# A change to a kernel

A Trainium2 kernel in Tile for eight cores. Each change is traced through the code before it is run; then its result is given, and at the end why.

## The inputs

From the reference program:

~~~python
kernel_name = 'mk_adaln_d1_jaxref_r4_85f897'
~~~

The reference program's inputs, by name, type and shape, before any split over the cores:

~~~text
L0_attn_x: bfloat16 [1, 2048, 1024]
L0_attn_Wq: bfloat16 [1024, 1024]
L0_attn_Wk: bfloat16 [1024, 256]
L0_attn_Wv: bfloat16 [1024, 256]
L0_attn_Wo: bfloat16 [1024, 1024]
L0_ffn_route_w: bfloat16 [8, 1024]
L0_ffn_A: bfloat16 [8, 16, 1024]
L0_ffn_Bw: bfloat16 [8, 1024, 16]
L0_c: bfloat16 [1, 1024]
L0_wmod: bfloat16 [1024, 6144]
~~~

## The kernel

This version passes the check below.

~~~python
from contextlib import ExitStack
import numpy as np
import concourse.bass as bass
from concourse import mybir
F32 = mybir.dt.float32
BF = mybir.dt.bfloat16
FP16 = mybir.dt.float16
U32 = mybir.dt.uint32
ACT = mybir.ActivationFunctionType
ALU = mybir.AluOpType
AX = mybir.AxisListType
ET = mybir.EngineType
PSUM = bass.MemoryType.PSUM
GROUPS = [list(range(8))]
MESH = ("core_a", "core_b", "hbm")
SCALE = 1.0 / float(np.sqrt(32.0))
STAND = 3.3 / (0.7978845608 * 32.0)
NC = 8
CT = 256
TK = 32
def input_shard_spec():
    return {
        "L0_attn_Wq": (None, MESH),
        "L0_attn_Wk": (None, MESH),
        "L0_attn_Wv": (None, MESH),
    }
def _tables():
    import ml_dtypes
    bf = ml_dtypes.bfloat16
    inv = (1.0 / 500000.0 ** (np.arange(0, 32, 2, dtype=np.float32) / 32)).astype(np.float32)
    fr = np.outer(np.arange(2048, dtype=np.float32), inv).astype(np.float32)
    c, s = np.cos(fr), np.sin(fr)
    cc = np.concatenate([c, c], 1).reshape(16, 128, 32).transpose(1, 0, 2)
    ss = np.concatenate([s, s], 1).reshape(16, 128, 32).transpose(1, 0, 2)
    rope = np.stack([cc, ss], 2).reshape(128, 16 * 2 * 32).astype(np.float16)
    eye = np.eye(128, dtype=np.float32)
    i = np.arange(128)
    pm = 0.25 * np.concatenate([i[:, None] // 4 == i[None, :] // 4, i[:, None] % 32 == i[None, :] % 32], 1)
    pm = np.ascontiguousarray(pm).astype(np.float32)
    iota = np.tile(np.arange(8, dtype=np.float32), (128, 1))
    f32c = np.ascontiguousarray(np.concatenate([eye, iota], 1)).astype(np.float32)
    km = np.where(i[None, :] < i[:, None], -1e30, 0.0)
    bfc = np.concatenate([km, eye, km.T], 1).astype(bf)
    return dict(rope=rope, pm=pm, f32c=f32c, bfc=bfc, eyeh=eye.astype(np.float16))
def kernel(tc, ins, outs):
    nc = tc.nc
    tb = {k: nc.inline_tensor(v, name="k_" + k) for k, v in _tables().items()}
    with ExitStack() as st:
        _body(tc, nc, ins, outs[0], tb, st)
def _after(tc, inst, dep):
    tc.add_manual_dep(inst.ins, dep.ins.name, mybir.DependencyInfo(
        mybir.DependencyClass.Sync, mybir.DependencyReason.DATA), reason="order")
def _body(tc, nc, ins, out, tb, st):
    x = ins["L0_attn_x"]
    cst = st.enter_context(tc.sbuf_pool(name="cst", bufs=1))
    big = st.enter_context(tc.sbuf_pool(name="big", bufs=1))
    wk = st.enter_context(tc.sbuf_pool(name="wk", bufs=3))
    ppool = st.enter_context(tc.sbuf_pool(name="pp", bufs=6))
    ps_s = st.enter_context(tc.tile_pool(name="ps_s", bufs=2, space=PSUM))
    ps_v = st.enter_context(tc.tile_pool(name="ps_v", bufs=1, space=PSUM))
    ps_m = st.enter_context(tc.tile_pool(name="ps_m", bufs=3, space=PSUM))
    def mm(shape, dt, name):
        return ps_m.tile(shape, dt, tag="mm", name=name)
    hold = [0]
    def take():
        while hold[0] >= 2:
            yield -1
        hold[0] += 1
    def free():
        hold[0] -= 1
    startup = ExitStack()
    startup.enter_context(tc.manual_schedule(engines={ET.PE, ET.Activation, ET.DVE, ET.Pool, ET.SP}))
    nc.scalar.preload_act_table_set("natural_log_exp_and_others")
    pid = nc.sync.partition_id()
    cb_ = cst.tile([128, 8], BF, name="c_in")
    nc.scalar.dma_start(out=cb_[:], in_=ins["L0_c"][0, :].rearrange("(p k) -> p k", k=8))
    pmt = cst.tile([128, 2, 128], F32, name="pmt")
    nc.scalar.dma_start(out=pmt[:].rearrange("p a b -> p (a b)"), in_=tb["pm"][:, :])
    idh = cst.tile([128, 128], FP16, name="idh")
    nc.scalar.dma_start(out=idh[:], in_=tb["eyeh"][:, :])
    wm = big.tile([128, 6, 8, 128], BF, name="wm")
    wmv = ins["L0_wmod"].rearrange("(p k) (m c) -> p k m c", k=8, m=6)
    def load_wm(m):
        return nc.sync.dma_start(out=wm[:, m], in_=wmv[:, :, m, bass.ds(pid * 128, 128)])
    xo = big.tile([128, NC, 256], BF, name="xo")
    xv = x[0].rearrange("(c s) (h d) -> h s c d", c=NC, h=4)
    xa = big.tile([128, NC, 256], BF, name="xa")
    xav = x[0].rearrange("(c r t) (h f) -> r (t h) c f", c=NC, r=8, h=4)
    def load_xa(a, b):
        return nc.sync.dma_start(out=xa[:, a:b, :], in_=xav[bass.ds(pid, 1), :, a:b, :].rearrange("o p c f -> (o p) c f"))
    load_xa(0, 1)
    load_wm(1)
    load_wm(0)
    wqkv = big.tile([128, 8, 192], BF, name="wqkv")
    nc.sync.dma_start(out=wqkv[:, :, 0:128], in_=ins["L0_attn_Wq"].rearrange("(k p) n -> p k n", p=128))
    nc.sync.dma_start(out=wqkv[:, :, 128:160], in_=ins["L0_attn_Wk"].rearrange("(k p) n -> p k n", p=128))
    nc.sync.dma_start(out=wqkv[:, :, 160:192], in_=ins["L0_attn_Wv"].rearrange("(k p) n -> p k n", p=128))
    rope = cst.tile([128, 16, 2, 32], FP16, name="rope")
    nc.sync.dma_start(out=rope[:].rearrange("p t a d -> p (t a d)"), in_=tb["rope"][:, :])
    fc = cst.tile([128, 136], F32, name="fc")
    bfc = cst.tile([128, 384], BF, name="bfc")
    nc.sync.dma_start(out=bfc[:], in_=tb["bfc"][:, :])
    def late0(dep):
        _after(tc, load_xa(1, 4), dep)
        _after(tc, nc.sync.dma_start(out=fc[:], in_=tb["f32c"][:, :]), dep)
        _after(tc, load_xa(4, 8), dep)
    eyef, iota8 = fc[:, 0:128], fc[:, 128:136]
    kmask, idb, qmask = bfc[:, 0:128], bfc[:, 128:256], bfc[:, 256:384]
    wo = big.tile([128, 8, 1024], BF, name="wo")
    an = big.tile([128, 1024], BF, name="an")
    rn = big.tile([8, 1024], BF, name="rn")
    bwn = big.tile([128, 8, 8, 16], BF, name="bwn")
    def late1(dep):
        for m in (2, 4, 3, 5):
            _after(tc, load_wm(m), dep)
        _after(tc, nc.sync.dma_start(out=an[:], in_=ins["L0_ffn_A"].rearrange("e r d -> (e r) d")), dep)
        _after(tc, nc.sync.dma_start(out=rn[:], in_=ins["L0_ffn_route_w"][:, :]), dep)
    def late2(dep):
        for h in range(4):
            _after(tc, nc.sync.dma_start(out=xo[32 * h:32 * h + 32, :, :], in_=xv[h, bass.ds(pid * TK, TK), :, :]), dep)
        wov = ins["L0_attn_Wo"].rearrange("(k p) n -> p k n", p=128)
        bwv = ins["L0_ffn_Bw"].rearrange("e (j p) r -> p e j r", p=128)
        for k in range(8):
            _after(tc, nc.sync.dma_start(out=bwn[:, k], in_=bwv[:, k]), dep)
        for k in range(8):
            _after(tc, nc.sync.dma_start(out=wo[:, k], in_=wov[:, k]), dep)
    q4s = [big.tile([128, 2, 4, 64], FP16, name=f"q4_{c}") for c in range(NC)]
    k4s = [big.tile([128, 2, 2, 64], FP16, name=f"k4_{c}") for c in range(NC)]
    V = big.tile([128, 16, 33], BF, name="V")
    ones = cst.tile([128, 128], F32, name="ones")
    onesh = cst.tile([128, 128], FP16, name="onesh")
    half = cst.tile([128, 2], F32, name="half")
    Lst = cst.tile([128, NC, 8], F32, name="Lst")
    nc.gpsimd.memset(half[:, 0:1], -0.5)
    nc.gpsimd.memset(half[:, 1:2], 0.5)
    nc.gpsimd.memset(onesh[:], 0.0)
    nc.gpsimd.memset(onesh[0:1, :], 1.0)
    wb = cst.tile([128, 192], FP16, name="wb")
    nc.gpsimd.memset(wb[:], 0.0)
    ab = cst.tile([128, 144], FP16, name="ab")
    nc.gpsimd.memset(ab[:], 0.0)
    nc.gpsimd.memset(V[:, :, 32:33], 1.0)
    nc.gpsimd.memset(ones[:], 1.0)
    def init_qk(c):
        nc.gpsimd.memset(q4s[c][:, :, :, 32:64], 0.0)
        nc.gpsimd.memset(k4s[c][:, :, :, 32:33], 1.0)
        nc.gpsimd.memset(k4s[c][:, :, :, 33:64], 0.0)
    kT2 = big.tile([128, 2, 2048], FP16, name="kT2")
    nc.vector.memset(kT2[64:128, 0, :], 0.0)
    nc.vector.memset(kT2[0:64, 1, :], 0.0)
    for c in range(NC):
        init_qk(c)
    scs = cst.tile([128, 8, 3], BF, name="scs")
    def silu_c():
        cf = cst.tile([128, 8], F32, name="cf")
        nc.vector.tensor_copy(cf[:], cb_[:])
        ce = cst.tile([128, 8], F32, name="ce")
        nc.scalar.activation(ce[:], cf[:], ACT.Exp, scale=-1.0)
        yield
        nc.vector.tensor_scalar(ce[:], ce[:], 1.0, None, op0=ALU.add)
        nc.vector.reciprocal(ce[:], ce[:])
        nc.vector.tensor_tensor(cf[:], cf[:], ce[:], op=ALU.mult)
        res = cst.tile([128, 8], F32, name="res")
        nc.vector.tensor_copy(scs[:, :, 0], cf[:])
        nc.vector.tensor_tensor(res[:], cf[:], scs[:, :, 0], op=ALU.subtract)
        yield
        nc.vector.tensor_copy(scs[:, :, 1], res[:])
        nc.vector.tensor_tensor(res[:], res[:], scs[:, :, 1], op=ALU.subtract)
        nc.vector.tensor_copy(scs[:, :, 2], res[:])
        yield
    def mods(ms, tag, out_m):
        n = len(ms)
        pm = mm([128, n, 3], F32, "pm" + tag)
        for i, m in enumerate(ms):
            for k in range(8):
                nc.tensor.matmul(pm[:, i, :], lhsT=wm[:, m, k, :], rhs=scs[:, k, :],
                                 start=(k == 0), stop=(k == 7))
        if tag == "a":
            yield
        mod1 = cst.tile([128, n], F32, name="mod1" + tag)
        red = nc.vector.tensor_reduce(mod1[:], pm[:], axis=AX.X, op=ALU.add)
        if tag == "a":
            late0(red)
        mod = cst.tile([128, 8, n], F32, name="mod" + tag)
        with tc.collective(replica_groups=GROUPS, shared_outs=[mod[:]], sems=1, stream="m" + tag) as cc:
            (recv,) = cc.sems
            inc = cc.remote_dma_broadcast_einops(mod[:], mod1[:], remote_sem=recv, repeat="R p f -> S p R f")
            cc.wait_inc(recv, inc, acquire=[mod[:]])
        out_m.update({m: mod[:, :, i] for i, m in enumerate(ms)})
        yield 0
    def ln_stats(srcs, tag, w):
        n = len(srcs)
        st6 = wk.tile([128, n, 6], F32, tag="st6" + tag, name="st6" + tag)
        mv = wk.tile([128, 2, n], F32, tag="mv" + tag, name="mv" + tag)
        for i, src in enumerate(srcs):
            nc.vector.bn_stats(st6[:, i, :], src)
            nc.vector.bn_aggr(mv[:, :, i], st6[:, i, :])
        return mv
    def ln_mean(mv, tag, w):
        n = mv.shape[2]
        pl = mm([128, 2, n], F32, "pl")
        nc.tensor.matmul(pl[:].rearrange("p a n -> p (a n)"), lhsT=pmt[:, w, :], rhs=mv[:].rearrange("p a n -> p (a n)"),
                         start=True, stop=True)
        ms = wk.tile([128, 2, n], F32, tag="ms" + tag, name="ms" + tag)
        nc.vector.tensor_copy(ms[:], pl[:])
        d = wk.tile([128, n], F32, tag="d" + tag, name="d" + tag)
        nc.vector.tensor_tensor(d[:], mv[:, 0, :], ms[:, 0, :], op=ALU.subtract)
        nc.vector.tensor_tensor(d[:], d[:], d[:], op=ALU.mult)
        return ms, d
    def ln_rstd(ms, d, tag, w):
        n = d.shape[1]
        pl2 = mm([128, n], F32, "pl2")
        nc.tensor.matmul(pl2[:], lhsT=pmt[:, w, :], rhs=d[:], start=True, stop=True)
        rs = wk.tile([128, n], F32, tag="rs" + tag, name="rs" + tag)
        nc.vector.scalar_tensor_tensor(rs[:], pl2[:], 1e-5, ms[:, 1, :], op0=ALU.add, op1=ALU.add)
        nc.gpsimd.tensor_tensor(rs[:], rs[:], half[:, 0:1].to_broadcast([128, n]), op=ALU.pow)
        return rs
    def xhat(src, ms, rs, i, tag, eng=None):
        xh = wk.tile([128, 256], FP16, tag="xh" + tag, name="xh" + tag, bufs=8 if tag == "1" else 2)
        (eng or nc.vector).tensor_scalar(xh[:], src, ms[:, 0, i:i + 1], rs[:, i:i + 1], op0=ALU.subtract, op1=ALU.mult)
        return xh
    def xh_transposed(xh, dst, order, act=False):
        pt = mm([128, 2, 128], FP16, "pth")
        for k in range(2):
            nc.tensor.transpose(pt[:, k, :], xh[:, k * 128:(k + 1) * 128], idh[:])
        (nc.scalar.copy if act else nc.vector.tensor_copy)(dst.rearrange("p (h k) t -> p k h t", h=4),
                              pt[:].rearrange("p k (%s) -> p k h t" % order, h=4))
    gathered = set()
    hTg = [big.tile([128, 8, 8, TK], FP16, name=f"hTg{c}") for c in range(NC)]
    hown = [big.tile([128, 8, TK], FP16, name=f"hown{c}") for c in range(NC)]
    def send_h(c):
        g = hTg[c]
        with tc.collective(replica_groups=GROUPS, shared_outs=[g[:]], sems=1, stream=f"h{c % 2}") as cc:
            (recv,) = cc.sems
            inc = cc.remote_dma_broadcast_einops(g[:], hown[c][:], remote_sem=recv, repeat="R p k t -> S p k R t")
            cc.wait_inc(recv, inc, acquire=[g[:]])
        gathered.add(c)
    def ln1(cs, send=True):
        n = len(cs)
        t = "n%d" % n
        st6 = wk.tile([128, n, 6], F32, tag="st6" + t, name="st6" + t)
        mv = wk.tile([128, 2, n], F32, tag="mv" + t, name="mv" + t)
        for i, c in enumerate(cs):
            nc.vector.bn_stats(st6[:, i, :], xa[:, c, :])
            nc.vector.bn_aggr(mv[:, :, i], st6[:, i, :])
            yield 1
        ms, d = ln_mean(mv, t, 0)
        yield 2
        rs = ln_rstd(ms, d, t, 0)
        yield 2
        if cs[0] == 4:
            nb = wk.tile([128, n], F32, tag="nb", name="nb")
            nc.vector.scalar_tensor_tensor(nb[:], ms[:, 0, :], -1.0, rs[:], op0=ALU.mult, op1=ALU.mult)
            xhs = []
            for i, c in enumerate(cs):
                xh = wk.tile([128, 256], FP16, tag="xh1", name="xh1", bufs=8)
                nc.scalar.activation(xh[:], xa[:, c, :], ACT.Identity, scale=rs[:, i:i + 1], bias=nb[:, i:i + 1])
                xhs.append(xh)
                yield 1
        else:
            xhs = [xhat(xa[:, c, :], ms, rs, i, "1") for i, c in enumerate(cs)]
        yield 2
        for i, c in enumerate(cs):
            xh_transposed(xhs[i], hown[c][:], "t h", cs[0] == 4)
            if send:
                send_h(c)
            yield 1
    P = {}
    M2 = {}
    def prep_post():
        def gate(raw, name):
            sg = cst.tile([128, 8], F32, name=name + "_s")
            nc.vector.tensor_scalar(sg[:], raw, 0.0, 2.0, op0=ALU.is_ge, op1=ALU.mult)
            mg = cst.tile([128, 8], F32, name=name + "_m")
            nc.vector.tensor_scalar(mg[:], raw, -1.0, None, op0=ALU.mult)
            nc.vector.tensor_tensor(mg[:], mg[:], raw, op=ALU.max)
            nc.vector.tensor_scalar(mg[:], mg[:], 0.25, None, op0=ALU.max)
            nc.vector.tensor_scalar(sg[:], sg[:], -1.0, None, op0=ALU.add)
            nc.vector.tensor_tensor(mg[:], mg[:], sg[:], op=ALU.mult)
            return mg
        arr = big.tile([128, 8, 136], BF, name="arr")
        pa = mm([128, 8, 128], BF, "pa")
        for k in range(8):
            nc.tensor.transpose(pa[:, k, :], an[:, k * 128:(k + 1) * 128], idb)
        nc.scalar.copy(arr[:, :, 0:128], pa[:])
        yield 1
        pr = mm([128, 8, 8], BF, "pr")
        for k in range(8):
            nc.tensor.transpose(pr[:, k, :], rn[:, k * 128:(k + 1) * 128], idb[0:8, 0:8])
        nc.vector.tensor_copy(arr[:, :, 128:136], pr[:])
        yield 2
        ga = gate(M2[2], "ga")
        gab = big.tile([128, 256], F32, name="gab")
        yield from take()
        pg = mm([128, 256], F32, "pg")
        for h in range(4):
            dg = wk.tile([128, 2, 128], F32, tag="dg", name="dg")
            for k in range(2):
                nc.scalar.activation(dg[:, k, :], eyef, ACT.Copy, scale=ga[:, h * 2 + k:h * 2 + k + 1])
            yield 2
            nc.tensor.matmul(pg[32 * h:32 * h + 32, :], lhsT=ones[:, 0:32], rhs=dg[:].rearrange("p a b -> p (a b)"),
                             start=True, stop=True, tile_position=(0, 32 * h), skip_group_check=True)
        nc.vector.tensor_copy(gab[:], pg[:])
        free()
        yield 1
        cb1 = cst.tile([128, 8], F32, name="cb1")
        nc.vector.tensor_scalar(cb1[:], M2[4], 1.0, None, op0=ALU.add)
        sbh = cst.tile([128, 8], FP16, name="sbh")
        nc.vector.tensor_copy(sbh[:], M2[3])
        ar = big.tile([128, 8, 144], FP16, name="ar")
        rf = wk.tile([128, 8, 8], F32, tag="rf", name="rf")
        nc.vector.tensor_tensor(rf[:], arr[:, :, 128:136], cb1[:].unsqueeze(2).to_broadcast([128, 8, 8]), op=ALU.mult)
        nc.vector.tensor_copy(ar[:, :, 128:136], rf[:])
        nc.vector.tensor_tensor(ar[:, :, 136:144], rf[:], ar[:, :, 128:136], op=ALU.subtract)
        for k in range(8):
            if k % 2:
                nc.scalar.activation(ar[:, k, 0:128], arr[:, k, 0:128], ACT.Copy, scale=cb1[:, k:k + 1])
            else:
                nc.vector.tensor_scalar(ar[:, k, 0:128], arr[:, k, 0:128], cb1[:, k:k + 1], None, op0=ALU.mult)
            if k % 2 == 1:
                yield 1
        yield 1
        pb_ = mm([1, 136], F32, "pbias")
        for k in range(8):
            nc.tensor.matmul(pb_[:], lhsT=sbh[:, k:k + 1], rhs=arr[:, k, :], start=(k == 0), stop=(k == 7))
        abf = cst.tile([1, 136], F32, name="abf")
        nc.vector.tensor_copy(abf[:], pb_[:])
        nc.vector.tensor_copy(ab[0:1, 0:136], abf[:])
        nc.vector.tensor_tensor(ab[0:1, 136:144], abf[:, 128:136], ab[0:1, 128:136], op=ALU.subtract)
        yield 1
        gb = gate(M2[5], "gb")
        bwr = big.tile([128, 8, 8, 16], BF, name="bwr")
        for j in range(8):
            nc.vector.tensor_scalar(bwr[:, j], bwn[:, :, j, :], gb[:, j:j + 1], None, op0=ALU.mult)
            if j % 2 == 1:
                yield 1
        yield 2
        pb = mm([128, 8, 128], BF, "pb")
        for j in range(8):
            nc.tensor.transpose(pb[:, j, :], bwr[:, j].rearrange("p e r -> p (e r)"), idb)
        bwg = big.tile([128, 1024], BF, name="bwg")
        nc.vector.tensor_copy(bwg[:], pb[:].rearrange("p a b -> p (a b)"))
        P.update(gab=gab, ar=ar, ab=ab, bwg=bwg)
        yield 1
    qT = big.tile([128, 2, 2048], FP16, name="qT")
    wf = big.tile([128, 8, 192], FP16, name="wf")
    kap = cst.tile([128, 1], F32, name="kap")
    def fold_wqkv(M):
        ca1 = cst.tile([128, 8], F32, name="ca1")
        nc.vector.tensor_scalar(ca1[:], M[1], 1.0, None, op0=ALU.add)
        sah = cst.tile([128, 8], FP16, name="sah")
        nc.vector.tensor_copy(sah[:], M[0])
        stand_scale()
        for k in (5, 7, 6, 4, 3, 2, 1, 0):
            if k % 3 == 2:
                nc.scalar.activation(wf[:, k, :], wqkv[:, k, :], ACT.Copy, scale=ca1[:, k:k + 1])
            else:
                nc.vector.tensor_scalar(wf[:, k, :], wqkv[:, k, :], ca1[:, k:k + 1], None, op0=ALU.mult)
        yield
        pb = mm([1, 192], F32, "pbq")
        for k in range(8):
            nc.tensor.matmul(pb[:], lhsT=sah[:, k:k + 1], rhs=wqkv[:, k, :], start=(k == 0), stop=(k == 7))
        nc.vector.tensor_copy(wb[0:1, :], pb[:])
    def stand_scale():
        sq = cst.tile([128, 8, 32], F32, name="sq")
        s1 = cst.tile([128, 1], F32, name="s1")
        nc.scalar.activation(sq[:], wqkv[:, :, 128:160], ACT.Square, accum_out=s1[:])
        pk = mm([128, 1], F32, "pkap")
        nc.tensor.matmul(pk[:], lhsT=ones[:], rhs=s1[:], start=True, stop=True)
        nc.vector.tensor_copy(kap[:], pk[:])
        nc.gpsimd.tensor_tensor(kap[:], kap[:], half[:, 1:2], op=ALU.pow)
        nc.gpsimd.tensor_scalar(kap[:], kap[:], -STAND, None, op0=ALU.mult)
    def exact_block0():
        q4, k4 = q4s[0], k4s[0]
        pt = mm([128, 3, 128], FP16, "pt0")
        for p in range(2):
            nc.tensor.transpose(pt[:, p, :], q4[:, 0, 2 * p:2 * p + 2, :].rearrange("p h d -> p (h d)"), idh[:])
        nc.tensor.transpose(pt[:, 2, :], k4[:, 0].rearrange("p j d -> p (j d)"), idh[:])
        qk0 = wk.tile([128, 3, 128], FP16, tag="qk0", name="qk0")
        nc.vector.tensor_copy(qk0[:], pt[:])
        yield 1
        mx = wk.tile([128, 2, 2], F32, tag="mx", name="mx")
        pdd = [mm([128, 2, 128], F32, "s00") for j in range(2)]
        for j in range(2):
            nc.tensor.matmul(pdd[j][:], lhsT=idb, rhs=qmask.unsqueeze(1).to_broadcast([128, 2, 128]),
                             start=True, stop=False, skip_group_check=True)
        for p in range(2):
            for j in range(2):
                nc.tensor.matmul(pdd[j][:, p, :], lhsT=qk0[64 * j:64 * j + 32, p, :],
                                 rhs=qk0[64 * j:64 * j + 32, 2, :], start=False, stop=True,
                                 tile_position=(64 * j, 0), skip_group_check=True)
        yield 1
        for j in range(2):
            nc.vector.tensor_reduce(mx[:, :, j], pdd[j][:], axis=AX.X, op=ALU.max)
        nc.vector.tensor_scalar(q4[:, 0, :, 32], mx[:].rearrange("p a j -> p (a j)"), -1.0, None, op0=ALU.mult)
    first_mm = {}
    def qkv(c):
        q4, k4 = q4s[c], k4s[c]
        yield from take()
        ps = mm([128, 2, 192], F32, "qkv")
        def rope_of(b0, n):
            bs = slice(b0, b0 + n)
            t0 = c * 2 + b0
            A = wk.tile([128, 2, 5, 32], FP16, tag="rA", name="rA")
            B = wk.tile([128, 2, 5, 32], FP16, tag="rB", name="rB")
            src = ps[:, bs, 0:160].rearrange("p b (h d) -> p b h d", d=32)
            nc.vector.tensor_tensor(A[:, bs], src, rope[:, t0:t0 + n, 0, :].unsqueeze(2).to_broadcast([128, n, 5, 32]), op=ALU.mult)
            nc.vector.tensor_tensor(B[:, bs], src, rope[:, t0:t0 + n, 1, :].unsqueeze(2).to_broadcast([128, n, 5, 32]), op=ALU.mult)
            nc.vector.tensor_tensor(q4[:, bs, :, 0:16], A[:, bs, 0:4, 0:16], B[:, bs, 0:4, 16:32], op=ALU.subtract)
            nc.vector.tensor_tensor(q4[:, bs, :, 16:32], A[:, bs, 0:4, 16:32], B[:, bs, 0:4, 0:16], op=ALU.add)
            def kb(t, lo):
                return t[:, bs, 4:5, lo:lo + 16].to_broadcast([128, n, 2, 16])
            nc.vector.tensor_tensor(k4[:, bs, :, 0:16], kb(A, 0), kb(B, 16), op=ALU.subtract)
            nc.vector.tensor_tensor(k4[:, bs, :, 16:32], kb(A, 16), kb(B, 0), op=ALU.add)
            (nc.scalar.copy if c < 4 else nc.vector.tensor_copy)(V[:, t0:t0 + n, 0:32], ps[:, bs, 160:192])
        def stand_of(b0, n):
            l1 = wk.tile([128, 2, 4], F32, tag="l1", name="l1")
            nc.vector.tensor_reduce(l1[:, b0:b0 + n], q4[:, b0:b0 + n, :, 0:32], axis=AX.X, op=ALU.add,
                                    apply_absolute_value=True)
            nc.vector.tensor_scalar(q4[:, b0:b0 + n, :, 32], l1[:, b0:b0 + n], kap[:, 0:1], None, op0=ALU.mult)
        for b in range(2):
            for k in range(8):
                i = nc.tensor.matmul(ps[:, b, :],
                                     lhsT=hTg[c][:, k, 4 * b:4 * b + 4, :].rearrange("p r t -> p (r t)"),
                                     rhs=wf[:, k, :], start=(k == 0), stop=False)
                if c not in first_mm:
                    first_mm[c] = i
                if k % 2 == 1 and k < 7:
                    yield 1
            nc.tensor.matmul(ps[:, b, :], lhsT=onesh[:], rhs=wb[:], start=False, stop=True)
            if c == 0:
                rope_of(b, 1)
                if b == 1:
                    stand_of(1, 1)
                    free()
                    yield 2
                    yield from exact_block0()
                    hold[0] += 1
            elif b == 1:
                rope_of(0, 2)
                stand_of(0, 2)
            if b == 1:
                free()
            yield 1
        yield 4
        pq = mm([128, 3, 256], FP16, "pq")
        for b in range(2):
            for p in range(2):
                nc.tensor.transpose(pq[:, p, b * 128:(b + 1) * 128],
                                    q4[:, b, 2 * p:2 * p + 2, :].rearrange("p h d -> p (h d)"), idh[:])
            nc.tensor.transpose(pq[:, 2, b * 128:(b + 1) * 128], k4[:, b].rearrange("p j d -> p (j d)"), idh[:])
        nc.vector.tensor_copy(kT2[0:64, 0, c * CT:(c + 1) * CT], pq[0:64, 2, :])
        nc.vector.tensor_copy(kT2[64:128, 1, c * CT:(c + 1) * CT], pq[64:128, 2, :])
        (nc.scalar.copy if c < 4 else nc.vector.tensor_copy)(qT[:, :, c * CT:(c + 1) * CT], pq[:, 0:2, :])
        yield 1
    ctx = {}
    cgs = {}
    def emit_S(stp):
        c, kb = stp["k"]
        off = max(0, kb - 2 * c) * 128
        s = ps_s.tile([128, 2, 2, CT], F32, tag="s", name="s")
        diag = kb >= 2 * c
        for j in range(2):
            if diag:
                nc.tensor.matmul(s[:, j, :, off:off + 128], lhsT=idb, rhs=kmask.unsqueeze(1).to_broadcast([128, 2, 128]),
                                 start=True, stop=False, skip_group_check=True)
            nc.tensor.matmul(s[:, j, :, off:], lhsT=kT2[:, j, kb * 128:(kb + 1) * 128],
                             rhs=qT[:, :, c * CT + off:(c + 1) * CT],
                             start=not diag, stop=True, skip_group_check=True)
        Pt = ppool.tile([128, 2, 2, CT], BF, tag="P", name="P")
        nc.scalar.activation(Pt[:, :, :, off:], s[:, :, :, off:], ACT.Exp, scale=SCALE)
        stp["P"] = Pt
    def emit_PV(stp):
        c, kb = stp["k"]
        if kb == 0:
            ctx[c] = ps_v.tile([128, 2, 2, 2, 33], F32, tag="pv", name="pv")
        pv = ctx[c]
        Pt = stp["P"]
        for j in range(2):
            for p in range(2):
                for b in range(max(0, kb - 2 * c), 2):
                    nc.tensor.matmul(pv[:, j, p, b, :], lhsT=Pt[:, j, p, b * 128:(b + 1) * 128], rhs=V[:, kb, :],
                                     start=(kb == 0 and j == 0 and b == 0 and p == 0), stop=(kb == 2 * c + b),
                                     skip_group_check=True)
        if kb < 2 * c + 1:
            return
        ctxn = wk.tile([128, 2, 2, 2, 32], BF, tag="ctxn", name="ctxn")
        L = Lst[:, c, :].rearrange("p (j q b) -> p j q b", j=2, q=2)
        nc.vector.tensor_copy(L, pv[:, :, :, :, 32])
        rc = wk.tile([128, 2, 2, 2], F32, tag="rc", name="rc")
        nc.vector.reciprocal(rc[:], L)
        for j in range(2):
            nc.vector.tensor_tensor(ctxn[:, :, :, j, :].rearrange("t b p d -> t p b d"), pv[:, j, :, :, 0:32],
                                    rc[:, j].unsqueeze(3).to_broadcast([128, 2, 2, 32]), op=ALU.mult)
        ctx[c] = ctxn
    def send_ctx(c):
        ctxn = ctx[c]
        pc = mm([128, CT], BF, "pc")
        for b in range(2):
            nc.tensor.transpose(pc[:, b * 128:(b + 1) * 128], ctxn[:, b].rearrange("p a b d -> p (a b d)"), idb)
        ctxT = wk.tile([128, 8, TK], BF, tag="ctxT", name="ctxT")
        nc.vector.tensor_copy(ctxT[:].rearrange("p s t -> p (s t)"), pc[:])
        cg = big.tile([128, 8, TK], BF, name=f"cg{c}")
        with tc.collective(replica_groups=GROUPS, shared_outs=[cg[:]], sems=1, stream=f"a{c % 2}") as cc:
            (recv,) = cc.sems
            inc = cc.remote_dma_broadcast_einops(cg[:], ctxT[:], remote_sem=recv, rearrange="R p S t -> S p R t")
            cc.wait_inc(recv, inc, acquire=[cg[:]])
        cgs[c] = cg
    def post(c):
        cg = cgs[c]
        gab, ar, ab, bwg = P["gab"], P["ar"], P["ab"], P["bwg"]
        yield from take()
        w = mm([128, 256], F32, "w")
        for r in range(8):
            for n in range(4):
                nc.tensor.matmul(w[32 * n:32 * n + 32, :], lhsT=cg[:, r, :], rhs=wo[:, r, n * 256:(n + 1) * 256],
                                 start=(r == 0), stop=(r == 7), tile_position=(0, 32 * n), skip_group_check=True)
            if r == 3:
                yield 1
        x1 = wk.tile([128, 256], F32, tag="x1", name="x1")
        nc.vector.tensor_tensor(x1[:], w[:], gab[:], op=ALU.mult)
        free()
        (nc.vector if c == NC - 1 else nc.gpsimd).tensor_tensor(x1[:], x1[:], xo[:, c, :], op=ALU.add)
        mv = ln_stats([x1[:]], "2", 1)
        yield 3
        ms, d = ln_mean(mv, "2", 1)
        yield 2
        rs = ln_rstd(ms, d, "2", 1)
        xh = xhat(x1[:], ms, rs, 0, "2")
        yield 3
        h2 = wk.tile([128, 8, TK], FP16, tag="h2", name="h2")
        xh_transposed(xh, h2[:], "h t")
        yield 2
        pr = mm([TK, 144], F32, "pr2")
        for k in range(8):
            nc.tensor.matmul(pr[:], lhsT=h2[:, k, :], rhs=ar[:, k, :], start=(k == 0), stop=False)
        nc.tensor.matmul(pr[:], lhsT=onesh[:, 0:TK], rhs=ab[:], start=False, stop=True)
        lg = wk.tile([TK, 16], F32, tag="lg", name="lg")
        nc.vector.tensor_copy(lg[:, 8:16], pr[:, 136:144])
        nc.vector.tensor_tensor(lg[:, 0:8], pr[:, 128:136], lg[:, 8:16], op=ALU.add)
        m8 = wk.tile([TK, 8], F32, tag="m8", name="m8")
        nc.vector.max(m8[:], lg[:, 0:8])
        i8 = wk.tile([TK, 8], U32, tag="i8", name="i8")
        nc.vector.max_index(i8[:], m8[:], lg[:, 0:8])
        ix = wk.tile([TK, 1], F32, tag="ix", name="ix")
        nc.vector.tensor_copy(ix[:], i8[:, 0:1])
        rw = wk.tile([TK, 8], F32, tag="rw", name="rw")
        nc.vector.tensor_scalar(rw[:], iota8[0:TK], ix[:, 0:1], m8[:, 0:1], op0=ALU.is_equal, op1=ALU.mult)
        wh = wk.tile([TK, 8, 16], BF, tag="wh", name="wh")
        nc.vector.tensor_tensor(wh[:], pr[:, 0:128].rearrange("p (e r) -> p e r", r=16),
                                rw[:].unsqueeze(2).to_broadcast([TK, 8, 16]), op=ALU.mult)
        yield 4
        pw = mm([128, TK], BF, "pw")
        nc.tensor.transpose(pw[:], wh[:].rearrange("p e r -> p (e r)"), idb[0:TK, 0:TK])
        whT = wk.tile([128, TK], BF, tag="whT", name="whT")
        nc.vector.tensor_copy(whT[:], pw[:])
        yield 2
        po = mm([128, 256], F32, "po")
        for n in range(4):
            nc.tensor.matmul(po[32 * n:32 * n + 32, :], lhsT=whT[:], rhs=bwg[:, n * 256:(n + 1) * 256],
                             start=True, stop=True, tile_position=(0, 32 * n), skip_group_check=True)
        x2 = wk.tile([128, 256], BF, tag="x2", name="x2")
        nc.vector.tensor_tensor(x2[:], po[:], x1[:], op=ALU.add)
        og = big.tile([128, 8, 256], BF, name=f"og{c % 4}", tag=f"og{c % 4}")
        with tc.collective(replica_groups=GROUPS, shared_outs=[og[:]], sems=1, stream=f"o{c % 2}") as cc:
            (recv,) = cc.sems
            inc = cc.remote_dma_broadcast_einops(og[:], x2[:], remote_sem=recv, repeat="R p f -> S p R f")
            cc.wait_inc(recv, inc, acquire=[og[:]])
        for h in range(4):
            eng = nc.scalar if (c == NC - 1 and h % 2) else nc.sync
            eng.dma_start(out=out[0, c * CT:(c + 1) * CT, h * 256:(h + 1) * 256].rearrange("(r t) d -> t r d", t=TK),
                          in_=og[32 * h:32 * h + 32])
        yield 1
    def run(*gens):
        for g in gens:
            for _ in g:
                pass
    l0 = ln1([0], send=False)
    l1 = ln1([1, 2, 3], send=False)
    sc = silu_c()
    M1 = {}
    mg = mods((0, 1), "a", M1)
    next(l0)
    next(sc)
    next(l0)
    next(sc)
    next(l0)
    next(sc)
    next(l0)
    next(mg)
    next(mg)
    run(l0)
    send_h(0)
    run(fold_wqkv(M1))
    junk = ps_v.tile([128, 512], F32, tag="pv", name="junk")
    for _ in range(4):
        nc.tensor.matmul(junk[:, 0:384], lhsT=idh[:], rhs=wqkv[:, 0:2, :].rearrange("p a b -> p (a b)"),
                         start=True, stop=True)
    next(l1)
    next(l1)
    next(l1)
    q0 = qkv(0)
    for n in range(40):
        if next(q0, None) is None:
            break
        if n in (3, 5, 7, 8, 9, 10):
            next(l1)
        if n in (8, 9, 10):
            send_h(n - 7)
    run(l1)
    startup.close()
    tc.no_sync_barrier()
    steps = [dict(k=(c, kb)) for c in range(NC) for kb in range(2 * c + 2)]
    tasks = [("l4", lambda: ln1([4, 5, 6, 7])), ("q1", lambda: qkv(1)), ("mb", lambda: mods((2, 4, 3, 5), "b", M2)),
             ("q2", lambda: qkv(2)), ("q3", lambda: qkv(3)), ("q4", lambda: qkv(4)), ("pp", prep_post),
             ("q5", lambda: qkv(5)), ("p0", lambda: post(0)),
             ("p1", lambda: post(1)), ("q6", lambda: qkv(6)), ("p2", lambda: post(2)), ("p3", lambda: post(3)),
             ("q7", lambda: qkv(7)), ("p4", lambda: post(4)), ("p5", lambda: post(5)), ("p6", lambda: post(6))]
    sent = {}
    done = {"q0"}
    active = []
    LA = 2
    pe = [0.0]
    mm0 = nc.tensor.matmul
    def startable(name, i):
        if name[0] == "q":
            return int(name[1:]) in gathered
        if name[0] == "p" and name != "pp":
            return "pp" in done and sent.get(int(name[1:]), 10 ** 6) + 4 <= i
        return True
    def cost():
        return 0
    def advance(a, i):
        try:
            d = next(a[1])
            a[2] = i + abs(d)
            return d
        except StopIteration:
            active.remove(a)
            done.add(a[0])
    def fill(i, budget):
        n = 0
        while n < budget:
            k = 0
            while k < len(tasks) and len(active) < 3:
                if startable(tasks[k][0], i):
                    nm, f = tasks.pop(k)
                    active.append([nm, f(), i])
                else:
                    k += 1
                    if k > 2:
                        break
            a = next((a for a in active if a[2] <= i), None)
            if a is None:
                return
            if advance(a, i) != -1:
                n += 1
    def force(name):
        if name[0] == "q" and int(name[1:]) not in gathered:
            force("l1" if int(name[1:]) < 4 else "l4")
        while name not in done:
            a = next((a for a in active if a[0] == name), None)
            if a is None:
                k = next(k for k, t in enumerate(tasks) if t[0] == name)
                nm, f = tasks.pop(k)
                a = [nm, f(), 0]
                active.append(a)
            blocked = advance(a, 0) == -1
            for o in list(active):
                if o is not a and (blocked or o[0] == "l4"):
                    advance(o, 0)
    late1(first_mm[0])
    fill(0, 1)
    emitted = 0
    for i, s in enumerate(steps):
        c = s["k"][0]
        while emitted < min(len(steps), i + 1 + LA):
            force("q%d" % steps[emitted]["k"][0])
            if steps[emitted]["k"] == (2, 0):
                late2(first_mm[2])
            emit_S(steps[emitted])
            emitted += 1
        look = 3 if c < 2 else 7
        force("q%d" % steps[min(i + look, len(steps) - 1)]["k"][0])
        fill(i, 2)
        emit_PV(s)
        if i + 1 == len(steps) or steps[i + 1]["k"][0] != c:
            send_ctx(c)
            sent[c] = i
    active.insert(0, ["p7", post(NC - 1), 0])
    i = len(steps) + 4
    while active or tasks:
        fill(i, 1)
        for a in list(active):
            if advance(a, i) == -1:
                continue
        i += 1
~~~

## The check

Each version is built for the chip and then run in the instruction-level simulator with its race detector on. The run must end, and the outputs must be finite and agree with the reference within bounds. A version can fail by a data race, a semaphore race, a deadlock, NaN or inf, wrong values, a read of memory that it has not written, or a refusal by the build. The simulator fills memory that was never written with NaN and refuses most reads of bytes that still belong to an earlier tile. Tile gives a tile its slot at its first write; tiles of one tag take their slots in the order in which the code first writes them, while other ready work may be reordered; a deadlock over slots is found when the kernel is built.

## Change 1, to the kernel above

~~~diff
--- before.py
+++ after.py
@@ -39,8 +39,15 @@
     pm = np.ascontiguousarray(pm).astype(np.float32)
     iota = np.tile(np.arange(8, dtype=np.float32), (128, 1))
     f32c = np.ascontiguousarray(np.concatenate([eye, iota], 1)).astype(np.float32)
-    km = np.where(i[None, :] < i[:, None], -1e30, 0.0)
-    bfc = np.concatenate([km, eye, km.T], 1).astype(bf)
+    qm = np.where(i[None, :] > i[:, None], -1e30, 0.0)
+    dm = np.zeros((128, 4, 128), np.float32)
+    for j in range(2):
+        for t in range(64):
+            dm[64 * j + t, 0, t] = 1.0
+            dm[64 * j + t, 1, 64 + t] = 1.0
+            dm[64 * j + t, 2, :t] = -1e30
+            dm[64 * j + t, 3, :64 + t] = -1e30
+    bfc = np.concatenate([dm.reshape(128, 512), eye, qm], 1).astype(bf)
     return dict(rope=rope, pm=pm, f32c=f32c, bfc=bfc, eyeh=eye.astype(np.float16))
 def kernel(tc, ins, outs):
     nc = tc.nc
@@ -58,12 +65,12 @@
     ppool = st.enter_context(tc.sbuf_pool(name="pp", bufs=6))
     ps_s = st.enter_context(tc.tile_pool(name="ps_s", bufs=2, space=PSUM))
     ps_v = st.enter_context(tc.tile_pool(name="ps_v", bufs=1, space=PSUM))
-    ps_m = st.enter_context(tc.tile_pool(name="ps_m", bufs=3, space=PSUM))
+    ps_m = st.enter_context(tc.tile_pool(name="ps_m", bufs=2, space=PSUM))
     def mm(shape, dt, name):
         return ps_m.tile(shape, dt, tag="mm", name=name)
     hold = [0]
     def take():
-        while hold[0] >= 2:
+        while hold[0] >= 1:
             yield -1
         hold[0] += 1
     def free():
@@ -98,14 +105,15 @@
     rope = cst.tile([128, 16, 2, 32], FP16, name="rope")
     nc.sync.dma_start(out=rope[:].rearrange("p t a d -> p (t a d)"), in_=tb["rope"][:, :])
     fc = cst.tile([128, 136], F32, name="fc")
-    bfc = cst.tile([128, 384], BF, name="bfc")
+    bfc = cst.tile([128, 768], BF, name="bfc")
     nc.sync.dma_start(out=bfc[:], in_=tb["bfc"][:, :])
     def late0(dep):
         _after(tc, load_xa(1, 4), dep)
         _after(tc, nc.sync.dma_start(out=fc[:], in_=tb["f32c"][:, :]), dep)
         _after(tc, load_xa(4, 8), dep)
     eyef, iota8 = fc[:, 0:128], fc[:, 128:136]
-    kmask, idb, qmask = bfc[:, 0:128], bfc[:, 128:256], bfc[:, 256:384]
+    dm = bfc[:, 0:512].rearrange("p (a b) -> p a b", a=4)
+    idb, qmask = bfc[:, 512:640], bfc[:, 640:768]
     wo = big.tile([128, 8, 1024], BF, name="wo")
     an = big.tile([128, 1024], BF, name="an")
     rn = big.tile([8, 1024], BF, name="rn")
@@ -145,9 +153,7 @@
         nc.gpsimd.memset(q4s[c][:, :, :, 32:64], 0.0)
         nc.gpsimd.memset(k4s[c][:, :, :, 32:33], 1.0)
         nc.gpsimd.memset(k4s[c][:, :, :, 33:64], 0.0)
-    kT2 = big.tile([128, 2, 2048], FP16, name="kT2")
-    nc.vector.memset(kT2[64:128, 0, :], 0.0)
-    nc.vector.memset(kT2[0:64, 1, :], 0.0)
+    kT = big.tile([128, 2048], FP16, name="kT")
     for c in range(NC):
         init_qk(c)
     scs = cst.tile([128, 8, 3], BF, name="scs")
@@ -380,9 +386,10 @@
         nc.vector.tensor_copy(qk0[:], pt[:])
         yield 1
         mx = wk.tile([128, 2, 2], F32, tag="mx", name="mx")
-        pdd = [mm([128, 2, 128], F32, "s00") for j in range(2)]
+        s0t = ps_s.tile([128, 2, 2, CT], F32, tag="s", name="s00")
+        pdd = [s0t[:, j, :, 0:128] for j in range(2)]
         for j in range(2):
-            nc.tensor.matmul(pdd[j][:], lhsT=idb, rhs=qmask.unsqueeze(1).to_broadcast([128, 2, 128]),
+            nc.tensor.matmul(pdd[j], lhsT=idb, rhs=qmask.unsqueeze(1).to_broadcast([128, 2, 128]),
                              start=True, stop=False, skip_group_check=True)
         for p in range(2):
             for j in range(2):
@@ -391,7 +398,7 @@
                                  tile_position=(64 * j, 0), skip_group_check=True)
         yield 1
         for j in range(2):
-            nc.vector.tensor_reduce(mx[:, :, j], pdd[j][:], axis=AX.X, op=ALU.max)
+            nc.vector.tensor_reduce(mx[:, :, j], pdd[j], axis=AX.X, op=ALU.max)
         nc.vector.tensor_scalar(q4[:, 0, :, 32], mx[:].rearrange("p a j -> p (a j)"), -1.0, None, op0=ALU.mult)
     first_mm = {}
     def qkv(c):
@@ -449,8 +456,7 @@
                 nc.tensor.transpose(pq[:, p, b * 128:(b + 1) * 128],
                                     q4[:, b, 2 * p:2 * p + 2, :].rearrange("p h d -> p (h d)"), idh[:])
             nc.tensor.transpose(pq[:, 2, b * 128:(b + 1) * 128], k4[:, b].rearrange("p j d -> p (j d)"), idh[:])
-        nc.vector.tensor_copy(kT2[0:64, 0, c * CT:(c + 1) * CT], pq[0:64, 2, :])
-        nc.vector.tensor_copy(kT2[64:128, 1, c * CT:(c + 1) * CT], pq[64:128, 2, :])
+        nc.vector.tensor_copy(kT[:, c * CT:(c + 1) * CT], pq[:, 2, :])
         (nc.scalar.copy if c < 4 else nc.vector.tensor_copy)(qT[:, :, c * CT:(c + 1) * CT], pq[:, 0:2, :])
         yield 1
     ctx = {}
@@ -460,35 +466,45 @@
         off = max(0, kb - 2 * c) * 128
         s = ps_s.tile([128, 2, 2, CT], F32, tag="s", name="s")
         diag = kb >= 2 * c
+        if diag:
+            for t in range(2):
+                for j in range(2):
+                    r = slice(64 * j, 64 * j + 64)
+                    nc.tensor.matmul(s[:, j, :, off:off + 128], lhsT=dm[r, t, :],
+                                     rhs=dm[r, 2 + t, :].unsqueeze(1).to_broadcast([64, 2, 128]),
+                                     start=(t == 0), stop=False, tile_position=(64 * j, 0), skip_group_check=True)
         for j in range(2):
-            if diag:
-                nc.tensor.matmul(s[:, j, :, off:off + 128], lhsT=idb, rhs=kmask.unsqueeze(1).to_broadcast([128, 2, 128]),
-                                 start=True, stop=False, skip_group_check=True)
-            nc.tensor.matmul(s[:, j, :, off:], lhsT=kT2[:, j, kb * 128:(kb + 1) * 128],
-                             rhs=qT[:, :, c * CT + off:(c + 1) * CT],
-                             start=not diag, stop=True, skip_group_check=True)
+            nc.tensor.matmul(s[:, j, :, off:], lhsT=kT[64 * j:64 * j + 33, kb * 128:(kb + 1) * 128],
+                             rhs=qT[64 * j:64 * j + 33, :, c * CT + off:(c + 1) * CT],
+                             start=not diag, stop=True, tile_position=(64 * j, 0), skip_group_check=True)
         Pt = ppool.tile([128, 2, 2, CT], BF, tag="P", name="P")
         nc.scalar.activation(Pt[:, :, :, off:], s[:, :, :, off:], ACT.Exp, scale=SCALE)
         stp["P"] = Pt
     def emit_PV(stp):
         c, kb = stp["k"]
         if kb == 0:
-            ctx[c] = ps_v.tile([128, 2, 2, 2, 33], F32, tag="pv", name="pv")
-        pv = ctx[c]
+            ctx[c] = [ps_v.tile([128, 2, 2, 2, 33], F32, tag=f"pv{t}", name=f"pv{t}") for t in range(2)]
+        pvs = ctx[c]
         Pt = stp["P"]
         for j in range(2):
             for p in range(2):
                 for b in range(max(0, kb - 2 * c), 2):
-                    nc.tensor.matmul(pv[:, j, p, b, :], lhsT=Pt[:, j, p, b * 128:(b + 1) * 128], rhs=V[:, kb, :],
-                                     start=(kb == 0 and j == 0 and b == 0 and p == 0), stop=(kb == 2 * c + b),
-                                     skip_group_check=True)
+                    for t in range(2):
+                        r = slice(64 * t, 64 * t + 64)
+                        nc.tensor.matmul(pvs[t][:, j, p, b, :], lhsT=Pt[r, j, p, b * 128:(b + 1) * 128], rhs=V[r, kb, :],
+                                         start=(kb == 0 and j == 0 and b == 0 and p == 0), stop=(kb == 2 * c + b),
+                                         tile_position=(64 * t, 0), skip_group_check=True)
         if kb < 2 * c + 1:
             return
+        pa = wk.tile([128, 2, 2, 2, 33], F32, tag="pva", name="pva")
+        nc.vector.tensor_copy(pa[:], pvs[0][:])
+        pv = wk.tile([128, 2, 2, 2, 33], F32, tag="pvs", name="pvs")
+        nc.vector.tensor_tensor(pv[:], pvs[1][:], pa[:], op=ALU.add)
         ctxn = wk.tile([128, 2, 2, 2, 32], BF, tag="ctxn", name="ctxn")
         L = Lst[:, c, :].rearrange("p (j q b) -> p j q b", j=2, q=2)
-        nc.vector.tensor_copy(L, pv[:, :, :, :, 32])
+        nc.gpsimd.tensor_copy(L, pv[:, :, :, :, 32])
         rc = wk.tile([128, 2, 2, 2], F32, tag="rc", name="rc")
-        nc.vector.reciprocal(rc[:], L)
+        nc.vector.reciprocal(rc[:], pv[:, :, :, :, 32])
         for j in range(2):
             nc.vector.tensor_tensor(ctxn[:, :, :, j, :].rearrange("t b p d -> t p b d"), pv[:, j, :, :, 0:32],
                                     rc[:, j].unsqueeze(3).to_broadcast([128, 2, 2, 32]), op=ALU.mult)
@@ -592,7 +608,7 @@
     run(l0)
     send_h(0)
     run(fold_wqkv(M1))
-    junk = ps_v.tile([128, 512], F32, tag="pv", name="junk")
+    junk = ps_v.tile([128, 512], F32, tag="pv0", name="junk")
     for _ in range(4):
         nc.tensor.matmul(junk[:, 0:384], lhsT=idh[:], rhs=wqkv[:, 0:2, :].rearrange("p a b -> p (a b)"),
                          start=True, stop=True)
~~~

### Trace

1. Hunks in order.
 - `_tables`: `bfc` becomes 4×128 `dm`, `eye` and `qm`, 768 columns.
 - Pools: `ps_m` drops from 3 bufs to 2, and `take` from 2 holders to 1.
 - `bfc` tile and views: `dm`, `idb`, `qmask`.
 - `kT2` [128,2,2048] and its two memsets become `kT` [128,2048].
 - `exact_block0`: scores move from two "mm" tiles to one "s" tile.
 - `qkv`: a single copy into `kT`.
 - `emit_S`: row-tiled masks and K=33 score matmuls.
 - `emit_PV`: two accumulators, `pv0` and `pv1`, added in SBUF; `L` is copied on GpSimd.
 - `junk`: tag becomes `pv0`.

2. PSUM space. An "s" tile is 2·2·256·4 = 4096 B, two banks, and two bufs give 4. `pv0` (2048 B because of `junk`) and `pv1` (1056 B, padded) take 2 banks. `ps_m` takes 2. The total is 8 of 8, so it fits exactly.

3. SBUF. `kT` saves 4096 B. `pva` and `pvs` add 2·3·1056 = 6336 B, and `bfc` adds 768 B, a net growth of about 3 KB. The large tiles sum to about 142 KB, `wk` to about 34 KB, `pp` to 12 KB and constants to about 10 KB. That is below the roughly 208 KiB usable.

4. Is the mask the same? For t=0, `lhsT` row τ selects output row τ<64, and `rhs` row τ is -1e30 where n<τ. For t=1 the output row is 64+τ, with -1e30 where n<64+τ. Each output row gets one nonzero product; the others are ±0. This equals the old `idb` times `km`. `qm[a,b]` is -1e30 for b>a, which equals the old `km.T`.

5. Accumulation bits in `emit_S`. Bank j holds `s[:, j]`, exactly 2 KiB. On a diagonal, `start=(t == 0)` clears it; t=1 adds; the score matmul runs with `start=not diag`, False. At kb=2c (off=0), columns 128:256 of each p have clear bits and are overwritten; the masked columns add. At kb=2c+1 only off=128 onward is written, and the activation reads only `off:`.

6. Could two row tiles meet in one bank? The Trainium skill's PSUM page says different row tiles may not write one bank together, and software must prevent it. In `emit_S`, row tile 64j always writes bank j. In `emit_PV`, row tile 64t writes only `pvs[t]`, under separate tags and therefore separate banks. `exact_block0` puts j in `s0t[:, j, :, 0:128]`, again bank j. No pair meets.

7. K=33 operands. `qT` row 64j+32 carries the stabiliser `q4[..., 32]`, and `kT` row 64j+32 the 1.0 from `init_qk`. Rows 33..63 were zero products, so dropping them changes nothing. `nc.vector.tensor_copy(kT[:, c * CT:(c + 1) * CT], pq[:, 2, :])` writes all 128 rows before use. The start partitions 0 and 64 match `tile_position`.

8. `emit_PV` start flags. At kb=0, j=p=b=0, each t issues one starting matmul, each in its own bank. Other (j,p,b) columns find clear bits and overwrite; later kb add. `V[r, kb, :]` includes the ones column, so both halves also sum the denominator. For c=0, kb=1 uses b=1 only, matching the written columns of `Pt`.

9. Evacuation. `tensor_copy(pa[:], pvs[0][:])` has one PSUM input; `tensor_tensor(pv[:], pvs[1][:], pa[:])` has one PSUM and one SBUF input, which VectorE allows. The GpSimd copy reads `pv`, now SBUF, so no GpSimd PSUM access occurs. Do the four free dimensions of the add exceed its three-dimensional pattern? The tiles are wholly contiguous and describe one run of 264 elements; whether the builder merges it is not printed, so a small doubt remains.

10. `pv` slots. `pv0` of c+1 is first written after `emit_PV` of c has emitted both evacuations. `junk` has no reader and precedes in code order.

11. Two "mm" slots. Tiles held over a yield are `ps` in `qkv`, `pg` and `w`, all under `take`, plus `pm` of `mods` "a", whose two `next(mg)` calls are adjacent. `pt0`, `pq`, `pl`, `pl2`, `pth`, `pr2`, `pw`, `po` and `pc` are consumed before their next yield. So at most one is held while one rotates. `exact_block0` runs after `free()`, and its scores no longer use "mm".

12. Does the Python driver still progress? In `force`, a blocked task advances every other active one, including the holder, so `take` is freed. In `fill`, -1 sets `a[2] = i + 1`, so the loop moves on.

13. Does slower pacing reorder a load after its reader? At i=3 the active list is q3, q4, pp; q4 returns -1 and pp takes its first step, reading only `an`, loaded by `late1`. `late2` is emitted at i=4, before `bwn` is read near i=28 and before any post. That order holds.

14. The tail. pp waits for q4's hold, takes `pg` near i=13 and ends near i=35. p0..p2 run to about i=54 and p3..p5 start near 55. At i=71 p3, p4, p5 are active and p7 is inserted, so four `x1` tiles meet three slots. Does this deadlock? p7's `x1` waits for p3's `x2`, which needs `po`. p7's `w` holds one "mm" slot, the other is free, and p3's `po` is emitted immediately after p7's yield, before p7's `pl`. p3's add is ready work that can go ahead, so the chain resolves. p6 starts only after these release.

15. Leftover names: `kmask` and `kT2` have no remaining use. `Lst` is written but no longer read by `reciprocal`, which reads `pv`.

16. Weighing. No certain fault appears. The riskiest new access is the pair of row tiles in `emit_PV`, closed by the `pv{t}` tags; the next risk is slot pressure from two "mm" bufs, closed by `while hold[0] >= 1`. The forecast is a pass, with residual doubt on a slot deadlock.

Verdict before the run: it passes the check (chance of passing: 77 in 100).

### Result

The version passed the check.

## Why change 1 passed

A near version deadlocked:

~~~text
concourse.bass_interp.DeadlockException: Deadlock detected!
Tile pth_414 (needed by I-415, InstMatmult from kernel.py::231) is waiting for a slot of tag 'mm' of pool 'ps_m' (bufs=2); all of that tag's slots are held by s00_406, s00_407.
If the tiles on a line above must be live at the same time, raise bufs= for their tag or give some of them another tag.
Core 0, ins I-416, InstMatmult from kernel.py::231 deadlocked waiting for instruction I-415, InstMatmult from kernel.py::231 to start in instruction I-416
Core 0, ins I-417, InstTensorCopy from kernel.py::232 deadlocked waiting for instruction I-416, InstMatmult from kernel.py::231 to complete in instruction I-417
[cut]
~~~

From that version to this one:

~~~diff
--- before.py
+++ after.py
@@ -387,7 +387,8 @@
         yield 1
         mx = wk.tile([128, 2, 2], F32, tag="mx", name="mx")
-        pdd = [mm([128, 2, 128], F32, "s00") for j in range(2)]
+        s0t = ps_s.tile([128, 2, 2, CT], F32, tag="s", name="s00")
+        pdd = [s0t[:, j, :, 0:128] for j in range(2)]
         for j in range(2):
-            nc.tensor.matmul(pdd[j][:], lhsT=idb, rhs=qmask.unsqueeze(1).to_broadcast([128, 2, 128]),
+            nc.tensor.matmul(pdd[j], lhsT=idb, rhs=qmask.unsqueeze(1).to_broadcast([128, 2, 128]),
                              start=True, stop=False, skip_group_check=True)
         for p in range(2):
@@ -398,5 +399,5 @@
         yield 1
         for j in range(2):
-            nc.vector.tensor_reduce(mx[:, :, j], pdd[j][:], axis=AX.X, op=ALU.max)
+            nc.vector.tensor_reduce(mx[:, :, j], pdd[j], axis=AX.X, op=ALU.max)
         nc.vector.tensor_scalar(q4[:, 0, :, 32], mx[:].rearrange("p a j -> p (a j)"), -1.0, None, op0=ALU.mult)
     first_mm = {}
~~~

The riskiest place is `ps_m` at `bufs=2` during startup, where `manual_schedule` fixes the order of PE and DVE. `exact_block0` yields between its score matmuls and the `tensor_reduce` that frees them. The driver calls `next(l1)` in that gap: of `q0`'s yields, n=8 follows `qk0`, n=9 follows the score matmuls, and n=10 follows the reduces. `l1` emits one `pth` at each of 8, 9 and 10.

The near version kept two `s00` tiles of tag "mm" live across n=9, so both slots were full. Its message says so: `pth_414` waits for a slot held by `s00_406, s00_407`. The transpose I-415 cannot start, and the copy I-417 waits behind it. The reduces that would release the slots are emitted after that copy on DVE, likely the closing edge of the cycle, since the message is cut.

In this version `s0t = ps_s.tile(...)` takes one "s" slot instead. No "mm" tile is live across n=9: `pt0` has gone into `qk0`, `ps` has had its last read before `free()`, and each `pth` is copied out before its yield. Inside `s0t`, `pdd` j lies inside one 2048-byte bank, a different one for each j, so row tile 64j keeps its own bank. Tile found the near deadlock while building, so no program reached a chip.

The trace in hindsight. The forecast was right. Step 11 decided it: it counted "mm" tiles held over yields and noted that the scores "no longer use 'mm'". It did not follow `next(l1)` at n=9, the meeting that broke the near version, so the cause is reached only in part. The recount agrees: 4+2+2 banks, 6336+768−4096 = 3008 bytes, and the driver at i=3 (q3 advances, q4 returns −1, pp starts) with `late2` at i=4.

Step 14's times (13, 35, 54, 55, 71) are given without a shown count; a recount of the driver agrees with them. The pass settles its slot doubt, and also step 9's doubt about the four-dimensional add being accepted. Step 9 rested on unprinted builder behaviour.

To carry over. When a PSUM pool loses a buffer, count the tiles of that tag live across every generator yield, including other generators the driver advances there. Under a fixed engine order, check that their release is not emitted behind the new tile's own reader.
